# A change to a kernel

A Trainium2 kernel in raw Bass for eight cores. Each change is traced through the code before it is run; then its result is given, and at the end why.

## The inputs

From the reference program:

~~~python
kernel_name = 'mk_seq_preln_d1_jaxref_2048_480d27'
~~~

The reference program's inputs, by name, type and shape, before any split over the cores:

~~~text
L0_attn_u: float32 [1, 8192, 2048]
L0_attn_A_factors: float32 [8, 2, 2]
L0_attn_W_b_rank: float32 [2048, 64]
L0_attn_W_b_state: float32 [64, 256]
L0_attn_W_c_rank: float32 [256, 64]
L0_attn_W_c_model: float32 [64, 2048]
L0_attn_D_vec: float32 [2048]
L0_ffn_gate_w: int32 [8192, 2048]
L0_ffn_gate_scale: float32 [8192]
L0_ffn_up_w: int32 [8192, 2048]
L0_ffn_up_scale: float32 [8192]
L0_ffn_down_w: int32 [2048, 8192]
L0_ffn_down_scale: float32 [2048]
~~~

## The kernel

This version passes the check below. Parts that the changes do not touch are left out, as marked.

~~~python
import numpy as np
import concourse.bass as bass
import concourse.mybir as mybir
from concourse.bass_utils import run_bass_kernel_spmd
from contextlib import ExitStack
F32 = mybir.dt.float32
BF16 = mybir.dt.bfloat16
F16 = mybir.dt.float16
U8 = mybir.dt.uint8
AF = mybir.ActivationFunctionType
ALU = mybir.AluOpType
NCORE = 8
T = 1024
H = 512
KC = 16
D = 2048
NG = 4
NP = 8
UG = 3 * NP
NU = NG * UG
WB = NP * 128
NX = 8
NR = 3
NW = 3
EPS = 1e-5
LAG = 7
def build_nc():
    nc = bass.Bass("TRN2", target_bir_lowering=False)
    u_in = nc.dram_tensor("u_in", [D, T], F32, kind="ExternalInput")
    w_d = nc.dram_tensor("w_d", [NU, 128, 4 * WB], U8, kind="ExternalInput")
    wbr_d = nc.dram_tensor("wbr_d", [128, KC * 64], F32, kind="ExternalInput")
    wcmt_d = nc.dram_tensor("wcmt_d", [128, KC * 64], F32, kind="ExternalInput")
    wbs_d = nc.dram_tensor("wbs_d", [64, 256], F32, kind="ExternalInput")
    wcr_d = nc.dram_tensor("wcr_d", [128, 128], F32, kind="ExternalInput")
    wcm_d = nc.dram_tensor("wcm_d", [64, D], F32, kind="ExternalInput")
    dv_d = nc.dram_tensor("dv_d", [128, KC], F32, kind="ExternalInput")
    dvr_d = nc.dram_tensor("dvr_d", [1, D], F32, kind="ExternalInput")
    af_d = nc.dram_tensor("af_d", [1, 32], F32, kind="ExternalInput")
    gsc_d = nc.dram_tensor("gsc_d", [128, 64], F32, kind="ExternalInput")
    usc_d = nc.dram_tensor("usc_d", [128, 64], F32, kind="ExternalInput")
    dsc_d = nc.dram_tensor("dsc_d", [128, KC], F32, kind="ExternalInput")
    out_d = nc.dram_tensor("out_d", [D, T], F32, kind="ExternalOutput")
    ctx = ExitStack()
    sb = lambda name, shape, dt: ctx.enter_context(nc.sbuf_tensor(name, shape, dt))
    sem = lambda name: ctx.enter_context(nc.semaphore(name))
    with nc.sbuf_tensor("xln", [128, KC * T], BF16) as xln:
# ... lines 47 to 49 left out
    sbe = lambda name, shape, dt: early.enter_context(nc.sbuf_tensor(name, shape, dt))
    with nc.sbuf_tensor("xu", [128, 3 * T], F16) as xu:
        pass
    xsq = sbe("xsq", [128, 4 * T], BF16)
    t3c = sbe("t3c", [128, D], BF16)
    rows = sbe("rows", [35, T], F32)
    cf = sbe("cf", [128, 2 * T], F16)
    early.close()
# ... lines 58 to 63 left out
    p1_sb = sbe("p1_sb", [64, T], BF16)
    g2_sb = sbe("g2_sb", [128, T], BF16)
    e_sb = sbe("e_sb", [128, T], BF16)
    early.close()
    w2 = sb("w2", [128, 7 * WB], F16)
    w_sb = (w0, w1, w2)
    with nc.sbuf_tensor("x_sb", [128, KC * T], F32) as x_sb:
# ... lines 71 to 74 left out
    with nc.sbuf_tensor("wt_sb", [128, 8 * 64], BF16) as wt_sb:
# ... lines 76 to 78 left out
    q2_sb = sbe("q2_sb", [64, 256], F32)
    qt_sb = sbe("qt_sb", [128, 128], F32)
    wcr_sb = sbe("wcr_sb", [128, 128], F32)
    onesf = sbe("onesf", [128, 128], F32)
    ident = sbe("ident", [128, 128], F32)
    identb = sbe("identb", [128, 128], BF16)
    identh = sbe("identh", [128, 128], F16)
    wbr_f = sbe("wbr_f", [128, KC * 64], F32)
    wcm_f = sbe("wcm_f", [128, KC * 64], F32)
    wsum = sbe("wsum", [128, 64], F32)
    r2b = sbe("r2b", [128, T], BF16)
    early.close()
    ts0 = sb("ts0", [128, 4 * H], F32)
# ... lines 92 to 97 left out
    af_sb = sb("af_sb", [64, 32], F32)
    g_sb = sb("g_sb", [64, 128], BF16)
    m_sb = sb("m_sb", [64, 64], BF16)
    sel = sb("sel", [128, 2], BF16)
    wc = sb("wc", [128, KC * 4], BF16)
    dv_sb = sb("dv_sb", [128, KC], F32)
# ... lines 104 to 107 left out
    sm = sb("sm", [128, 12 * 8], F32)
    rcol = sb("rcol", [128, 3 * 8], BF16)
    t3x = sb("t3x", [128, T], BF16)
    t3w = sb("t3w", [65, D], BF16)
    zx = sb("zx", [65, T], BF16)
    r1b = sb("r1b", [128, T], BF16)
    xs = sb("xs", [128, T], F32)
    eps_sb = sb("eps_sb", [128, 1], F32)
    n128 = sb("n128", [128, 1], F32)
    bank = [ctx.enter_context(nc.psum_tensor(f"bank{i}", [128, T], F32)) for i in range(4)]
    PA, PQ, PX, PS = bank
    Y = (PX, PS)
    PB = ((bank[0][:, 0:H], bank[0][:, H:T], bank[1][:, 0:H], bank[1][:, H:T]),
# ... lines 121 to 134 left out
    zero_set = sem("zero_set")
    wt_zero = sem("wt_zero")
    bfly = sem("bfly")
    wbr_sum = sem("wbr_sum")
# ... lines 139 to 146 left out
    wdv_mm = sem("wdv_mm")
    wdv_cent = sem("wdv_cent")
    dvc_done = sem("dvc_done")
    dsum_done = sem("dsum_done")
    dsum_mm = sem("dsum_mm")
    ndm_done = sem("ndm_done")
    t3c_mm = sem("t3c_mm")
    t3c_cp = sem("t3c_cp")
    m_mm = sem("m_mm")
    m_cp = sem("m_cp")
    qt_mm = sem("qt_mm")
    qt_cp = sem("qt_cp")
    gw_mm = sem("gw_mm")
    gw_cp = sem("gw_cp")
    x_cast = sem("x_cast")
    x_sq = sem("x_sq")
# ... lines 163 to 165 left out
    p1s_cp = [sem("p1s_cp0"), sem("p1s_cp1")]
    rowa_cp = sem("rowa_cp")
    rowc_cp = sem("rowc_cp")
    g_mm = sem("g_mm")
    g2_cp = [sem("g2_cp0"), sem("g2_cp1")]
    zx_cp = sem("zx_cp")
    mg_mm = sem("mg_mm")
    e_done = sem("e_done")
    st_mm = sem("st_mm")
    es_mm = sem("es_mm")
    stat = sem("stat")
    var1 = sem("var1")
    ln_done = sem("ln_done")
    r_done = sem("r_done")
    var2 = sem("var2")
    rc_done = sem("rc_done")
    wt_done = sem("wt_done")
    r1_mm = sem("r1_mm")
    r1_cp = sem("r1_cp")
    r2_mm = sem("r2_mm")
    r2_cp = sem("r2_cp")
    sa_mm = sem("sa_mm")
    sx_mm = sem("sx_mm")
# ... lines 189 to 233 left out
    def xk(k, lo=0, hi=T):
        return x_sb[:, k * T + lo:k * T + hi]
    def tile8(a):
        return a.rearrange("p (t c) -> p t c", t=8)
    def sm8(i):
        return sm[:, i * 8:(i + 1) * 8]
    def res_chunk(n):
        gr, what, j = unit(n)
        ci = NP * gr + j - 1
        return ci if what == 0 and 0 <= ci < KC else None
    def xlnk(k, lo=0, hi=T):
        return xln[:, k * T + lo:k * T + hi]
    def xhk(k):
        return xh[:, k * T:(k + 1) * T]
    def half(hh):
        return hh * H, (hh + 1) * H
    def unit(n):
        gr, i = divmod(n + 2, UG)
        if i < 2 * NP:
            return gr, i % 2, i // 2
        return gr, 2, i - 2 * NP
    def c11_count(n):
        gr, what, j = unit(n)
        return 2 * NP * gr + (NP if what == 2 else 0) + j
    def pair_tiles(gr, j):
        return 2 * NP * gr + j, 2 * NP * gr + NP + j
    A11, A12, A22, S3, S1, S2, S4 = range(7)
    def wblk(n, b):
        return w_sb[(n + 2) % NW][:, b * WB:(b + 1) * WB]
    def wk(n, b, k):
        return w_sb[(n + 2) % NW][:, b * WB + k * 128:b * WB + (k + 1) * 128]
    B11, T3, B21, B22, T1, T2, T4 = range(7)
    def hk(b, j):
        return hb[:, (b * NP + j) * H:(b * NP + j + 1) * H]
    def xk16(b, k):
        if b < T1:
            o = ((b // 2) * NP + k) * T + (b % 2) * H
            return xh[:, o:o + H]
        o = ((b - T1) * NP + k) * H
        return xt[:, o:o + H]
    def xall(b):
        if b < T1:
            v = xh[:, (b // 2) * NP * T:(b // 2 + 1) * NP * T]
            v = v.rearrange("p (k s) -> p k s", s=T)
            return v[:, :, (b % 2) * H:(b % 2 + 1) * H]
        v = xt[:, (b - T1) * NP * H:(b - T1 + 1) * NP * H]
        return v.rearrange("p (k s) -> p k s", s=H)
    C11, U2, P1, U3 = range(4)
    def ts(n, i):
        return ts_sb[n % 2][:, i * H:(i + 1) * H]
    def sg(i):
        return sg_sb[:, i * H:(i + 1) * H]
    with nc.Block() as blk:
        @blk.sync
        def _(y):
            y.dma_start(wbr_f[:, :], wbr_d[:, :]).then_inc(wbr_in, 16)
            per = KC // NX
            for q in range(NX):
                y.dma_start(x_v[:, per * q:per * (q + 1), :],
                            u_v[:, per * q:per * (q + 1), :]).then_inc(x_in[q], 16)
                if q == 0:
                    y.dma_start(wcm_f[:, :], wcmt_d[:, :]).then_inc(wcm_in, 16)
            for u in range(NR):
                y.dma_start(raw_sb[u][:, :], w_d[u, :, :]).then_inc(raw_in[u], 16)
            for c in range(KC):
                y.wait_ge(x_in[c * NX // KC], 16)
                y.dma_start(out_v[:, c, :], xk(c)).then_inc(x1_st, 16)
# ... lines 301 to 327 left out
        def _(g):
            g.memset(t3c[64:128, :], 0.0).then_inc(zero_set, 1)
            g.wait_ge(zero_set, 1)
            g.memset(t3c[96:97, :], 1.0).then_inc(zero_set, 1)
            g.memset(rows[:, :], 0.0).then_inc(zero_set, 1)
            g.dma_start(gs_sb[:, :], gsc_d[:, :]).then_inc(scl_in, 16)
            g.dma_start(us_sb[:, :], usc_d[:, :]).then_inc(scl_in, 16)
            g.dma_start(ds_sb[:, :], dsc_d[:, :]).then_inc(scl_in, 16)
            g.wait_ge(ones_set, 1)
            g.wait_ge(zero_set, 3)
            g.affine_select(ident[:, :], onesf[:, :], pattern=[[1, 128]], base=0,
                            channel_multiplier=-1, compare_op=ALU.is_equal,
                            fill=0.0).then_inc(ident_set, 1)
            g.dma_start(t3c[64:65, :], dvr_d[:, :]).then_inc(t3c_in, 16)
            qs = (q0_sb, q1_sb)
            def butterfly(lvl):
                a, b = 1 << lvl, 128 >> lvl
                def v4(q):
                    return q[:, :].rearrange("p (a i b) -> p a i b", a=a, i=2, b=b)
                def fac(i):
                    col = lvl * 4 + 2 * i
                    f = af_sb[:, col:col + 2].unsqueeze(1).unsqueeze(3)
                    return f.to_broadcast([64, a, 2, b])
                src, dst, tmp = v4(qs[lvl % 2]), v4(qs[(lvl + 1) % 2]), v4(q2_sb)
                if lvl > 0:
                    g.wait_ge(bfly, 3 * lvl)
                g.tensor_mul(dst, src[:, :, 0:1, :].to_broadcast([64, a, 2, b]), fac(0)).then_inc(bfly, 1)
                g.tensor_mul(tmp, src[:, :, 1:2, :].to_broadcast([64, a, 2, b]), fac(1)).then_inc(bfly, 1)
                g.wait_ge(bfly, 3 * lvl + 2)
                g.tensor_add(dst, dst, tmp).then_inc(bfly, 1)
            g.wait_ge(af_in, 32)
            for lvl in range(8):
                butterfly(lvl)
            g.dma_start(t3w[0:64, :], wcm_d[:, :]).then_inc(t3w_in, 16)
            g.dma_start(t3w[64:65, :], dvr_d[:, :]).then_inc(t3w_in, 16)
            g.wait_ge(qt_mm, 1)
            g.memset(wt_sb[:, :], 0.0).then_inc(wt_zero, 1)
            g.wait_ge(raw_in[0], 16)
            for b in range(4):
                g.tensor_scalar_add(wblk(-2, b), raw_sb[0][:, b * WB:(b + 1) * WB],
                                    -128.0).then_inc(conv0[0], 1)
            g.wait_ge(x1_st, 16 * KC)
            for n in range(NU - 3):
                gr, what, c = unit(n)
                ci = res_chunk(n)
                if ci is not None:
# ... lines 374 to 392 left out
        def _(t):
            t.wait_ge(ones_set, 1)
            t.wait_ge(wbr_sum, 1)
            t.matmul(PS[:, 0:64], onesf[:, :], wsum[:, :], start=True, stop=True).then_inc(wbr_mm, 1)
            def wcm_mean():
                t.wait_ge(wcm_sum, 1)
                t.matmul(PS[:, H:H + 64], onesf[:, :], wsum[:, :],
                         start=True, stop=True).then_inc(wcm_mm, 1)
            def wdv_mean():
                t.wait_ge(dsum_done, 2)
                t.matmul(PS[:, 64:66], onesf[:, :], dsum[:, :],
                         start=True, stop=True).then_inc(dsum_mm, 1)
                t.wait_ge(wdv_sum, 1)
                t.matmul(PS[:, H + 64:H + 128], onesf[:, :], wsum[:, :],
                         start=True, stop=True).then_inc(wdv_mm, 1)
            def t3c_tiles(half_of):
                t.wait_ge(idents_cp, 2)
                t.wait_ge(wq1_done, 1)
                t.wait_ge(ndm_done, 1)
                t.wait_ge(wdv_cent, 1)
                if half_of > 0:
                    t.wait_ge(t3c_cp, half_of)
                for i in range(8):
                    k = 8 * half_of + i
                    mm = t.matmul(PS[0:64, i * 128:(i + 1) * 128], wb[:, k * 128 + 64:(k + 1) * 128],
                                  identb[:, :], start=True, stop=True)
                mm.then_inc(t3c_mm, 1)
            def gram():
                t.wait_ge(t3c_cp, 2)
                for k in range(KC):
                    w = wb[:, k * 128 + 64:(k + 1) * 128]
                    mm = t.matmul(PS[0:64, 0:64], w, w, start=(k == 0), stop=(k == KC - 1))
                mm.then_inc(m_mm, 1)
            def state_t():
                t.wait_ge(ident_set, 1)
                t.wait_ge(bfly, 24)
                t.matmul(PS[:, H:H + 64], q0_sb[:, 0:128], ident[0:64, 0:64],
                         start=True, stop=True)
                t.matmul(PS[:, H + 64:H + 128], q0_sb[:, 128:256], ident[0:64, 0:64],
                         start=True, stop=True).then_inc(qt_mm, 1)
            def state_g():
                t.wait_ge(att_in, 16)
                t.wait_ge(qt_cp, 1)
                t.matmul(PS[0:64, H:H + 64], qt_sb[:, 0:64], wcr_sb[:, 0:64],
                         start=True, stop=False)
                t.matmul(PS[0:64, H:H + 64], qt_sb[:, 64:128], wcr_sb[:, 64:128],
                         start=False, stop=True).then_inc(gw_mm, 1)
            def pass_b(k):
                for hh in range(2):
                    lo, hi = half(hh)
                    mm = t.matmul(PQ[:, lo:hi], wb[:, k * 128:(k + 1) * 128], xlnk(k, lo, hi),
                                  start=(k == 0), stop=(k == KC - 1))
                mm.then_inc(b_mm, 1)
            for k in range(KC):
                st, sp = (k == 0), (k == KC - 1)
                sq = (k % 4) * T
                t.wait_ge(x_cast, k + 1)
                if k == 0:
                    t.wait_ge(wbr_cent, 1)
                    t.wait_ge(dvc_done, 4)
                if k == LAG:
                    t.wait_ge(wdv_cent, 1)
                for hh in range(2):
                    lo, hi = half(hh)
                    mm = t.matmul(PA[:, lo:hi], wa[:, k * 128:(k + 1) * 128], xlnk(k, lo, hi),
                                  start=st, stop=sp)
                mm.then_inc(a_mm, 1)
                t.wait_ge(x_sq, k + 1)
                for hh in range(2):
                    lo, hi = half(hh)
                    mm = t.matmul(PX[0:3, lo:hi], wc[:, k * 4:k * 4 + 3], xsq[:, sq + lo:sq + hi],
                                  start=st, stop=sp)
                mm.then_inc(c_mm, 1)
                if k == 1:
                    wcm_mean()
                if k == 5:
                    wdv_mean()
                if k == 7:
                    t3c_tiles(0)
                if k == 9:
                    t3c_tiles(1)
                if k == 11:
                    gram()
                if k == 12:
                    state_t()
                if k == 14:
                    state_g()
                if k >= LAG:
                    pass_b(k - LAG)
            for k in range(KC - LAG, KC - 5):
                pass_b(k)
            t.wait_ge(gw_cp, 2)
            t.wait_ge(m_cp, 1)
            for hh in range(2):
                lo, hi = half(hh)
                t.wait_ge(p1s_cp[hh], 1)
                t.matmul(PS[:, lo:hi], g_sb[:, :], p1_sb[:, lo:hi],
                         start=True, stop=True).then_inc(g_mm, 1)
            for k in range(KC - 5, KC):
                pass_b(k)
            for hh in range(2):
                lo, hi = half(hh)
                t.wait_ge(g2_cp[hh], 1)
                t.matmul(PQ[0:64, lo:hi], m_sb[:, :], g2_sb[0:64, lo:hi], start=False, stop=True,
                         skip_group_check=True).then_inc(mg_mm, 1)
            t.wait_ge(rowa_cp, 1)
            t.wait_ge(rowc_cp, 1)
            for i in range(8):
                mm = t.matmul(PA[:, i * 35:(i + 1) * 35], rows[:, i * 128:(i + 1) * 128],
                              ident[0:35, 0:35], start=True, stop=True)
            mm.then_inc(st_mm, 1)
            t.wait_ge(e_done, 2)
            for i in range(8):
                mm = t.matmul(PA[:, H + i * 2:H + i * 2 + 2], e_sb[:, i * 128:(i + 1) * 128],
                              sel[:, :], start=True, stop=True)
            mm.then_inc(es_mm, 1)
            def spread(ps, of, mm_sem):
                for i in range(8):
                    mm = t.matmul(ps[:, i * 128:(i + 1) * 128], of(i), identb[:, :],
                                  start=True, stop=True)
                    if i == 3:
                        mm.then_inc(mm_sem, 1)
                mm.then_inc(mm_sem, 1)
            def idle_work(n):
                for i in range(n):
                    t.matmul(PA[:, 0:H], identb[:, :], xlnk(i, 0, H), start=True, stop=True)
            t.wait_ge(rc_done, 1)
            spread(PQ, lambda i: rcol[:, i:i + 1].to_broadcast([128, 128]), r1_mm)
            idle_work(6)
            t.wait_ge(rc_done, 2)
            spread(PX, lambda i: rcol[:, 8 + i:9 + i].to_broadcast([128, 128]), r2_mm)
            t.wait_ge(wt_done, 1)
            spread(PS[0:64, :], lambda i: rcol[:, 16 + i:17 + i].to_broadcast([128, 64]), sa_mm)
            t.wait_ge(wt_done, 3)
            spread(PS[64:128, :], lambda i: wt_sb[:, i * 64:(i + 1) * 64], sx_mm)
            idle_work(12)
            t.wait_ge(t3c_in, 16)
            def ymm(k):
                t.wait_ge(xu_done, k + 1)
                if k == 0:
                    t.wait_ge(t3x_done, 3)
                    t.wait_ge(r2_cp, 2)
                if k >= 2:
                    t.wait_ge(xln_done, k - 1)
                for hh in range(2):
                    lo, hi = half(hh)
                    t.matmul(Y[k % 2][:, lo:hi], t3c[0:97, k * 128:(k + 1) * 128], t3x[0:97, lo:hi],
                             start=True, stop=False)
                    mm = t.matmul(Y[k % 2][:, lo:hi], identh[:, :],
                                  xu[:, (k % 3) * T + lo:(k % 3) * T + hi], start=False, stop=True)
                mm.then_inc(y_mm, 1)
            def std(k, u):
                for i in range(4):
                    lo, hi = half(i % 2)
                    b = (A11, A12, S3, A22)[2 * (i // 2) + k // NP]
                    mm = t.matmul(PB[u][i], wk(u - 2, b, k % NP), xh[:, k * T + lo:k * T + hi],
                                  start=(k == 0), stop=(k == KC - 1))
                    if k == KC - 1:
                        mm.then_inc((std_gate, std_up)[u], 1)
                return mm
            for k in range(KC + 1):
                if k < KC:
                    ymm(k)
                if k >= 1:
                    t.wait_ge(xln_done, k)
                    if k == 1:
                        t.wait_ge(conv0[0], 4)
                        t.wait_ge(r1_cp, 2)
                    std(k - 1, 0)
            t.wait_ge(conv0[1], 4)
            for k in range(KC):
                mm = std(k, 1)
                if k == NP - 1:
                    mm.then_inc(std_half, 1)
            for n in range(NU - 2):
                gr, what, j = unit(n)
                BA, BB, BC, BD = PB[n % 2]
# ... lines 570 to 617 left out
                for k in range(NP):
                    mm = t.matmul(BA, wk(n, A12, k), mv(B21, k), start=False, stop=(k == NP - 1),
                                  skip_group_check=True)
                mm.then_inc(p2_mm, 1)
                ci = res_chunk(n)
                if ci is not None:
# ... lines 624 to 628 left out
                    for hh in range(2):
                        lo, hi = half(hh)
                        t.matmul(PB[(n + 1 + hh) % 2][1], t3w[:, ci * 128:(ci + 1) * 128],
                                 zx[:, lo:hi], start=True, stop=True).then_inc(res_mm, 1)
                t.wait_ge(u3_done, n + 1)
                if fresh:
# ... lines 635 to 637 left out
                for k in range(NP):
                    mm = t.matmul(BD, wk(n, A22, k), mv(T4, k), start=False, stop=(k == NP - 1),
                                  skip_group_check=True)
                mm.then_inc(p4_mm, 1)
                t.wait_ge(c22_done, n + 1)
                t.wait_ge(s_done, 4 * n + 4)
                for k in range(NP):
                    mm = t.matmul(BC, wk(n, S4, k), mv(B22, k), start=False, stop=(k == NP - 1),
                                  skip_group_check=True)
                mm.then_inc(p3_mm, 1)
        @blk.scalar
        def _(s):
            s.dma_start(dv_sb[:, :], dv_d[:, :]).then_inc(dv_in, 16)
            s.dma_start(af_sb[:, :], af_d[0:1, :].to_broadcast([64, 32])).then_inc(af_in, 16)
            s.dma_start(q0_sb[:, :], wbs_d[:, :]).then_inc(af_in, 16)
            s.dma_start(wcr_sb[:, :], wcr_d[:, :]).then_inc(att_in, 16)
            s.wait_ge(ones_set, 3)
            for k in range(KC):
                s.wait_ge(x_in[k * NX // KC], 16)
                if k >= 4:
                    s.wait_ge(c_mm, k - 3)
                s.activation(xsq[:, (k % 4) * T:(k % 4 + 1) * T], xk(k),
                             AF.Square).then_inc(x_sq, 1)
                if k in (9, 11):
                    i = (k - 9) // 2
                    s.wait_ge(t3c_mm, i + 1)
                    s.copy(t3c[0:64, i * T:(i + 1) * T], PS[0:64, :]).then_inc(t3c_cp, 1)
            def convert0(b):
                s.wait_ge(raw_in[1], 16)
                s.activation(wblk(-1, b), raw_sb[1][:, b * WB:(b + 1) * WB], AF.Identity,
                             bias=n128[:, :]).then_inc(conv0[1], 1)
            def rstd(i, var_sem):
                s.wait_ge(var_sem, 1)
                s.activation(sm8(8 + i), sm8(3 if i == 0 else 7), AF.Ln,
                             bias=eps_sb[:, :]).then_inc(ln_done, 1)
                s.wait_ge(ln_done, i + 1)
                s.activation(sm8(10 + i), sm8(8 + i), AF.Exp, scale=-0.5).then_inc(r_done, 1)
            s.wait_ge(a_mm, KC)
            s.copy(p1_sb[:, 0:H], PA[0:64, 0:H]).then_inc(p1s_cp[0], 1)
            s.wait_ge(p1s_cp[1], 1)
            s.copy(rows[0:3, :], PA[64:67, :]).then_inc(rowa_cp, 1)
            s.wait_ge(g_mm, 1)
            s.copy(g2_sb[:, 0:H], PS[:, 0:H]).then_inc(g2_cp[0], 1)
            rstd(0, var1)
            for hh in range(2):
                lo, hi = half(hh)
                s.wait_ge(r1_mm, hh + 1)
                s.copy(r1b[:, lo:hi], PQ[:, lo:hi]).then_inc(r1_cp, 1)
            rstd(1, var2)
            s.wait_ge(r2_mm, 1)
            s.copy(r2b[:, 0:H], PX[:, 0:H]).then_inc(r2_cp, 1)
            s.wait_ge(sx_mm, 2)
            s.copy(t3x[64:128, :], PS[64:128, :]).then_inc(t3x_done, 1)
            for k in range(KC):
                s.wait_ge(y_mm, k + 1)
                s.copy(xhk(k), Y[k % 2][:, :]).then_inc(xln_done, 1)
                if k == 1:
                    s.copy(zx[0:64, :], g2_sb[0:64, :]).then_inc(zx_cp, 1)
                if k == 4:
                    s.activation(zx[64:65, :], rows[0:1, :], AF.Identity, scale=-1.0).then_inc(zx_cp, 1)
                if k % 4 == 3:
                    convert0(k // 4)
            s.wait_ge(scl_in, 48)
            s.wait_ge(x1_st, 16 * KC)
            def convert(n, b):
                if b == 0:
                    s.wait_ge(raw_in[(n + 2) % NR], 16 * ((n + 2) // NR + 1))
                    if n >= NW:
                        s.wait_ge(p3_mm, n - NW + 1)
                    elif n == 1:
                        s.wait_ge(std_gate, 4)
                    elif n == 2:
                        s.wait_ge(std_up, 4)
                s.activation(w_sb[(n + 2) % NW][:, b * WB:(b + 2) * WB],
                             raw_sb[(n + 2) % NR][:, b * WB:(b + 2) * WB], AF.Identity,
                             bias=n128[:, :]).then_inc(conv, 1)
# ... lines 714 to 722 left out
            for n in range(NU - 2):
                gr, what, j = unit(n)
                BA = PB[n % 2][0]
                s.wait_ge(p1_mm, n + 1)
                if n >= 2:
# ... lines 728 to 731 left out
                    if pwhat == 2:
                        s.wait_ge(out_st[n % 2], 32 * (4 * pgr + pj // 2 + 1))
                s.copy(ts(n, P1), BA).then_inc(p1_cp, 1)
                if n + 2 < NU - 2:
                    convert(n + 2, 0)
# ... lines 737 to 758 left out
        def _(v):
            v.memset(onesf[:, :], 1.0).then_inc(ones_set, 1)
            v.memset(eps_sb[:, :], EPS)
            v.memset(n128[:, :], -128.0)
            v.memset(sel[:, :], 0.0)
            wa_v = wa[:, :].rearrange("p (k r) -> p k r", r=128)
            wb_v = wb[:, :].rearrange("p (k r) -> p k r", r=128)
# ... lines 766 to 769 left out
            v.drain()
            v.memset(sel[0:64, 0:1], 2.0 / D)
            v.memset(sel[64:128, 1:2], 1.0 / D)
            v.memset(wa_v[:, :, 64:65], 1.0 / D)
            v.memset(wc_v[:, :, 0:1], 1.0 / D)
            v.drain().then_inc(ones_set, 2)
            def stack_sum(src, sem_of):
                v.tensor_reduce(wsum[:, :], src[:, :].rearrange("p (k r) -> p r k", r=64),
                                axis=mybir.AxisListType.X, op=ALU.add).then_inc(sem_of, 1)
            def centre(dst, src, lo, sem_of):
                v.scalar_tensor_tensor(dst, PS[:, lo:lo + 64].unsqueeze(1).to_broadcast([128, KC, 64]),
                                       -1.0 / D, src, ALU.mult, ALU.add).then_inc(sem_of, 1)
            def cast(k):
                v.wait_ge(x_in[k * NX // KC], 16)
                v.tensor_copy(xlnk(k), xk(k)).then_inc(x_cast, 1)
# ... lines 785 to 795 left out
                                op=ALU.add).then_inc(dsum_done, 1)
            v.wait_ge(wbr_mm, 1)
            centre(wa_v[:, :, 0:64], wbr_v, 0, wbr_cent)
            v.wait_ge(ident_set, 1)
            v.tensor_copy(identb[:, :], ident[:, :]).then_inc(idents_cp, 1)
            v.tensor_copy(identh[:, :], ident[:, :]).then_inc(idents_cp, 1)
            cast(0)
            cast(1)
            v.wait_ge(wcm_in, 16)
            stack_sum(wcm_f, wcm_sum)
            cast(2)
            v.wait_ge(wcm_mm, 1)
            centre(wcm_v, wcm_v, H, wcm_cent)
            cast(3)
            v.wait_ge(wcm_cent, 1)
            v.tensor_copy(wb_v[:, :, 64:128], wcm_v).then_inc(wq1_done, 1)
            v.wait_ge(wq1_done, 1)
            v.tensor_mul(wcm_v, wcm_v,
                         dv_sb[:, :].unsqueeze(2).to_broadcast([128, KC, 64])).then_inc(wdv_done, 1)
            cast(4)
            v.wait_ge(wdv_done, 1)
            stack_sum(wcm_f, wdv_sum)
            cast(5)
            v.wait_ge(dsum_mm, 1)
            v.tensor_scalar_mul(ndm[:, :], PS[:, 64:66], -1.0).then_inc(ndm_done, 1)
            v.wait_ge(wdv_mm, 1)
            centre(wb_v[:, :, 0:64], wcm_v, H + 64, wdv_cent)
            for k in range(6, KC):
                cast(k)
                if k == 13:
                    v.wait_ge(m_mm, 1)
                    v.tensor_scalar_mul(m_sb[:, :], PS[0:64, 0:64], 0.5).then_inc(m_cp, 1)
                if k == 14:
                    v.wait_ge(qt_mm, 1)
                    v.tensor_copy(qt_sb[:, :], PS[:, H:H + 128]).then_inc(qt_cp, 1)
            v.wait_ge(gw_mm, 1)
            for i in range(2):
                v.tensor_copy(g_sb[:, i * 64:(i + 1) * 64], PS[0:64, H:H + 64]).then_inc(gw_cp, 1)
            v.wait_ge(a_mm, KC)
            v.tensor_copy(p1_sb[:, H:T], PA[0:64, H:T]).then_inc(p1s_cp[1], 1)
            v.wait_ge(c_mm, KC)
            v.tensor_copy(rows[32:35, :], PX[0:3, :]).then_inc(rowc_cp, 1)
            v.wait_ge(g_mm, 2)
            v.tensor_copy(g2_sb[:, H:T], PS[:, H:T]).then_inc(g2_cp[1], 1)
            for hh in range(2):
                lo, hi = half(hh)
                v.wait_ge(g2_cp[hh], 1)
                v.wait_ge(mg_mm, hh + 1)
                v.tensor_mul(e_sb[:, lo:hi], PQ[:, lo:hi], g2_sb[:, lo:hi]).then_inc(e_done, 1)
            m0, e1, e2, s0, f1, f2 = [tile8(st6[:, :])[:, :, i] for i in (0, 1, 2, 32, 33, 34)]
            tok = PA[:, H:H + 16].rearrange("p (t c) -> p t c", t=8)
            gyy, gxy = tok[:, :, 0], tok[:, :, 1]
            zm, v1, vv, r1, r2 = sm8(1), sm8(3), sm8(7), sm8(10), sm8(11)
            a0, a1, a2, a3 = sm8(0), sm8(4), sm8(5), sm8(6)
            mu, mr = sm8(2), sm8(6)
            def after(i):
                v.wait_ge(stat, i)
            v.wait_ge(st_mm, 1)
            v.tensor_copy(st6[:, :], PA[:, 0:280]).then_inc(stat, 1)
            after(1)
            v.tensor_mul(a0, m0, m0).then_inc(stat, 1)
# ... lines 857 to 869 left out
            after(7)
            v.tensor_mul(a2, a2, m0).then_inc(stat, 1)
            after(9)
            v.tensor_sub(a1, f1, a1).then_inc(stat, 1)
            after(10)
            v.tensor_sub(a2, f2, a2).then_inc(stat, 1)
            v.wait_ge(es_mm, 1)
            after(11)
            v.tensor_add(a1, gxy, a1).then_inc(stat, 1)
            after(12)
            v.tensor_sub(a2, a2, a3).then_inc(stat, 1)
            v.wait_ge(r_done, 1)
            v.tensor_copy(rcol[:, 0:8], r1).then_inc(rc_done, 1)
            after(14)
            v.tensor_add(a2, gyy, a2).then_inc(stat, 1)
            v.tensor_mul(mu, zm, r1).then_inc(stat, 1)
            after(15)
            v.tensor_mul(vv, a2, r1).then_inc(stat, 1)
            v.tensor_mul(mr, m0, r1).then_inc(stat, 1)
            after(17)
            v.scalar_tensor_tensor(vv, a1, 2.0, vv, ALU.mult, ALU.add).then_inc(stat, 1)
            after(16)
            v.tensor_add(mu, mu, m0).then_inc(stat, 1)
            after(19)
            v.tensor_mul(vv, vv, r1).then_inc(stat, 1)
            after(21)
            v.wait_ge(var1, 1)
            v.tensor_add(vv, vv, v1).then_inc(stat, 1)
            after(22)
            v.tensor_scalar_max(vv, vv, 0.0).then_inc(var2, 1)
            v.wait_ge(r1_cp, 2)
            def coef(k):
                v.tensor_scalar(cf[:, (k % 2) * T:(k % 2 + 1) * T], r1b[:, :], dv_sb[:, k:k + 1], 1.0,
                                ALU.mult, ALU.add).then_inc(cf_done, 1)
            def xuk(k):
                return xu[:, (k % 3) * T:(k % 3 + 1) * T]
            coef(0)
            v.wait_ge(r_done, 2)
            v.tensor_copy(rcol[:, 8:16], r2).then_inc(rc_done, 1)
            v.tensor_mul(rcol[:, 16:24], r1, r2).then_inc(wt_done, 1)
            wt_v = tile8(wt_sb[:, :])
            v.wait_ge(wt_zero, 1)
            v.scalar_tensor_tensor(wt_v[:, :, 0:1], mr.unsqueeze(2), -1.0, r2.unsqueeze(2),
                                   ALU.mult, ALU.mult).then_inc(wt_done, 1)
            v.scalar_tensor_tensor(wt_v[:, :, 32:33], mu.unsqueeze(2), -1.0, r2.unsqueeze(2),
                                   ALU.mult, ALU.mult).then_inc(wt_done, 1)
            v.wait_ge(r2_mm, 2)
            v.tensor_copy(r2b[:, H:T], PX[:, H:T]).then_inc(r2_cp, 1)
            v.wait_ge(r2_cp, 2)
            v.tensor_mul(xuk(0), xlnk(0), r2b[:, :]).then_inc(xr_done, 1)
            for hh in range(2):
                lo, hi = half(hh)
                v.wait_ge(sa_mm, hh + 1)
                v.tensor_mul(t3x[0:64, lo:hi], PS[0:64, lo:hi],
                             g2_sb[0:64, lo:hi]).then_inc(t3x_done, 1)
            for k in range(1, KC + 1):
                if k < KC:
                    if k >= 3:
                        v.wait_ge(y_mm, k - 2)
                    v.tensor_mul(xuk(k), xlnk(k), r2b[:, :]).then_inc(xr_done, 1)
                    if k >= 2:
                        v.wait_ge(xu_done, k - 1)
# ... lines 932 to 936 left out
            def x_sum(o, a, op, b):
                v.tensor_tensor(xall(o), xall(a), xall(b), op).then_inc(xt_done, 1)
            def w_s1(n):
                v.wait_ge(conv, 2 * (n + 1))
                v.tensor_add(wblk(n, S1), wblk(n, S3), wblk(n, A22)).then_inc(s_done, 1)
            def w_s3(n):
                v.tensor_sub(wblk(n, S3), wblk(n, A11), wblk(n, S3)).then_inc(s_done, 1)
            def w_s2(n):
                v.wait_ge(s_done, 4 * n + 1)
                v.tensor_sub(wblk(n, S2), wblk(n, S1), wblk(n, A11)).then_inc(s_done, 1)
            def w_s4(n):
                v.wait_ge(s_done, 4 * n + 3)
                v.tensor_sub(wblk(n, S4), wblk(n, A12), wblk(n, S2)).then_inc(s_done, 1)
            def h_tile(o, j, src, m, i):
                v.scalar_tensor_tensor(hk(o, j), src, us_sb[:, m:m + 1], sg(i),
                                       ALU.mult, ALU.mult).then_inc(h_done, 1)
            def h_sums(gr, j):
                n0 = NP * gr + j
                v.wait_ge(h_done, 4 * (n0 + 1))
                v.tensor_sub(hk(T1, j), hk(T3, j), hk(B11, j)).then_inc(t_done, 1)
                v.tensor_sub(hk(T3, j), hk(B22, j), hk(T3, j)).then_inc(t_done, 1)
                v.wait_ge(t_done, 4 * n0 + 1)
                v.tensor_sub(hk(T2, j), hk(B22, j), hk(T1, j)).then_inc(t_done, 1)
                v.wait_ge(t_done, 4 * n0 + 3)
                v.tensor_sub(hk(T4, j), hk(B21, j), hk(T2, j)).then_inc(t_done, 1)
# ... lines 962 to 980 left out
            def last_add(o, src, c, sem_of):
                v.scalar_tensor_tensor(sg(o), src, ds_sb[:, c:c + 1], sg(o),
                                       ALU.mult, ALU.add).then_inc(sem_of, 1)
            def last_unit(n):
                BA, BB, BC, BD = PB[n % 2]
# ... lines 986 to 1006 left out
            for n in range(NU - 2):
                gr, what, j = unit(n)
                BA, BB, BC, BD = PB[n % 2]
# ... lines 1010 to 1051 left out
                if ci is not None:
                    v.wait_ge(xs_in, 16 * (ci + 1))
                    for hh in range(2):
                        lo, hi = half(hh)
                        v.wait_ge(res_mm, 2 * ci + hh + 1)
                        v.scalar_tensor_tensor(xs[:, lo:hi], xs[:, lo:hi], dv_sb[:, ci:ci + 1],
# ... lines 1058 to 1067 left out
                if ci is not None:
                    for hh in range(2):
                        lo, hi = half(hh)
                        v.wait_ge(res_rd, 2 * ci + hh + 1)
                        v.tensor_mul(xs[:, lo:hi], xs[:, lo:hi], r1b[:, lo:hi]).then_inc(res_done, 1)
                if what == 1:
                    v.wait_ge(silu_done, 3 * (hb_n - 1) + 3)
# ... lines 1075 to 1079 left out
_NC_CACHE = None
def kernel(L0_attn_u, L0_attn_A_factors, L0_attn_W_b_rank, L0_attn_W_b_state,
# ... lines 1082 to 1090 left out
    def lobyte(a):
        return np.ascontiguousarray(
            a.view(np.uint8).reshape(a.shape + (4,))[..., 0])
    def blocks(a, rows, rows2, lo, mid, hi):
        def blk(r, lo, hi):
            return a[r * 128:(r + 1) * 128, lo:hi].reshape(128, NP, 128).transpose(2, 1, 0)
        four = [blk(rows, lo, mid), blk(rows, mid, hi), blk(rows2, mid, hi), blk(rows2, lo, mid)]
        return np.stack(four, axis=1).reshape(128, 4 * WB)
    gate, up, down = lobyte(gate), lobyte(up), lobyte(down)
# ... lines 1100 to 1105 left out
        lo = 2 * WB * gr
# ... lines 1107 to 1125 left out
    if _NC_CACHE is None:
        _NC_CACHE = build_nc()
# ... lines 1128 to 1144 left out
~~~

## The check

Each version is built for the chip and then run in the instruction-level simulator with its race detector on. The run must end, and the outputs must be finite and agree with the reference within bounds. A version can fail by a data race, a semaphore race, a deadlock, NaN or inf, wrong values, a read of memory that it has not written, or a refusal by the build. The simulator fills memory that was never written with NaN and refuses most reads of bytes that still belong to an earlier tile.

## Change 1, to the kernel above

~~~diff
--- before.py
+++ after.py
@@ -23,7 +23,7 @@
 NR = 3
 NW = 3
 EPS = 1e-5
-LAG = 7
+BK = 11
 def build_nc():
     nc = bass.Bass("TRN2", target_bir_lowering=False)
     u_in = nc.dram_tensor("u_in", [D, T], F32, kind="ExternalInput")
@@ -291,7 +291,7 @@
             for q in range(NX):
                 y.dma_start(x_v[:, per * q:per * (q + 1), :],
                             u_v[:, per * q:per * (q + 1), :]).then_inc(x_in[q], 16)
-                if q == 0:
+                if q == 1:
                     y.dma_start(wcm_f[:, :], wcmt_d[:, :]).then_inc(wcm_in, 16)
             for u in range(NR):
                 y.dma_start(raw_sb[u][:, :], w_d[u, :, :]).then_inc(raw_in[u], 16)
@@ -360,10 +360,11 @@
                 butterfly(lvl)
             g.dma_start(t3w[0:64, :], wcm_d[:, :]).then_inc(t3w_in, 16)
             g.dma_start(t3w[64:65, :], dvr_d[:, :]).then_inc(t3w_in, 16)
-            g.wait_ge(qt_mm, 1)
-            g.memset(wt_sb[:, :], 0.0).then_inc(wt_zero, 1)
             g.wait_ge(raw_in[0], 16)
             for b in range(4):
+                if b == 2:
+                    g.wait_ge(qt_mm, 1)
+                    g.memset(wt_sb[:, :], 0.0).then_inc(wt_zero, 1)
                 g.tensor_scalar_add(wblk(-2, b), raw_sb[0][:, b * WB:(b + 1) * WB],
                                     -128.0).then_inc(conv0[0], 1)
             g.wait_ge(x1_st, 16 * KC)
@@ -426,6 +427,7 @@
             def state_t():
                 t.wait_ge(ident_set, 1)
                 t.wait_ge(bfly, 24)
+                t.wait_ge(t3c_cp, 2)
                 t.matmul(PS[:, H:H + 64], q0_sb[:, 0:128], ident[0:64, 0:64],
                          start=True, stop=True)
                 t.matmul(PS[:, H + 64:H + 128], q0_sb[:, 128:256], ident[0:64, 0:64],
@@ -450,8 +452,6 @@
                 if k == 0:
                     t.wait_ge(wbr_cent, 1)
                     t.wait_ge(dvc_done, 4)
-                if k == LAG:
-                    t.wait_ge(wdv_cent, 1)
                 for hh in range(2):
                     lo, hi = half(hh)
                     mm = t.matmul(PA[:, lo:hi], wa[:, k * 128:(k + 1) * 128], xlnk(k, lo, hi),
@@ -463,49 +463,46 @@
                     mm = t.matmul(PX[0:3, lo:hi], wc[:, k * 4:k * 4 + 3], xsq[:, sq + lo:sq + hi],
                                   start=st, stop=sp)
                 mm.then_inc(c_mm, 1)
-                if k == 1:
+                if k == 3:
                     wcm_mean()
-                if k == 5:
+                if k == 7:
                     wdv_mean()
-                if k == 7:
+                if k >= BK:
+                    if k == BK:
+                        t.wait_ge(wdv_cent, 1)
+                    pass_b(2 * (k - BK))
+                    pass_b(2 * (k - BK) + 1)
+                if k == 12:
                     t3c_tiles(0)
-                if k == 9:
-                    t3c_tiles(1)
-                if k == 11:
-                    gram()
-                if k == 12:
-                    state_t()
-                if k == 14:
-                    state_g()
-                if k >= LAG:
-                    pass_b(k - LAG)
-            for k in range(KC - LAG, KC - 5):
-                pass_b(k)
+            bk = 2 * (KC - BK)
+            t3c_tiles(1)
+            pass_b(bk)
+            pass_b(bk + 1)
+            state_t()
+            pass_b(bk + 2)
+            state_g()
+            pass_b(bk + 3)
+            gram()
             t.wait_ge(gw_cp, 2)
-            t.wait_ge(m_cp, 1)
             for hh in range(2):
                 lo, hi = half(hh)
                 t.wait_ge(p1s_cp[hh], 1)
                 t.matmul(PS[:, lo:hi], g_sb[:, :], p1_sb[:, lo:hi],
                          start=True, stop=True).then_inc(g_mm, 1)
-            for k in range(KC - 5, KC):
-                pass_b(k)
-            for hh in range(2):
-                lo, hi = half(hh)
-                t.wait_ge(g2_cp[hh], 1)
-                t.matmul(PQ[0:64, lo:hi], m_sb[:, :], g2_sb[0:64, lo:hi], start=False, stop=True,
-                         skip_group_check=True).then_inc(mg_mm, 1)
             t.wait_ge(rowa_cp, 1)
             t.wait_ge(rowc_cp, 1)
             for i in range(8):
                 mm = t.matmul(PA[:, i * 35:(i + 1) * 35], rows[:, i * 128:(i + 1) * 128],
                               ident[0:35, 0:35], start=True, stop=True)
             mm.then_inc(st_mm, 1)
-            t.wait_ge(e_done, 2)
-            for i in range(8):
-                mm = t.matmul(PA[:, H + i * 2:H + i * 2 + 2], e_sb[:, i * 128:(i + 1) * 128],
-                              sel[:, :], start=True, stop=True)
-            mm.then_inc(es_mm, 1)
+            for k in range(bk + 4, KC):
+                pass_b(k)
+            t.wait_ge(m_cp, 1)
+            for hh in range(2):
+                lo, hi = half(hh)
+                t.wait_ge(g2_cp[hh], 1)
+                t.matmul(PQ[0:64, lo:hi], m_sb[:, :], g2_sb[0:64, lo:hi], start=False, stop=True,
+                         skip_group_check=True).then_inc(mg_mm, 1)
             def spread(ps, of, mm_sem):
                 for i in range(8):
                     mm = t.matmul(ps[:, i * 128:(i + 1) * 128], of(i), identb[:, :],
@@ -513,14 +510,19 @@
                     if i == 3:
                         mm.then_inc(mm_sem, 1)
                 mm.then_inc(mm_sem, 1)
+            t.wait_ge(rc_done, 1)
+            spread(PX, lambda i: rcol[:, i:i + 1].to_broadcast([128, 128]), r1_mm)
+            t.wait_ge(e_done, 2)
+            for i in range(8):
+                mm = t.matmul(PA[:, H + i * 2:H + i * 2 + 2], e_sb[:, i * 128:(i + 1) * 128],
+                              sel[:, :], start=True, stop=True)
+            mm.then_inc(es_mm, 1)
             def idle_work(n):
                 for i in range(n):
                     t.matmul(PA[:, 0:H], identb[:, :], xlnk(i, 0, H), start=True, stop=True)
-            t.wait_ge(rc_done, 1)
-            spread(PQ, lambda i: rcol[:, i:i + 1].to_broadcast([128, 128]), r1_mm)
             idle_work(6)
             t.wait_ge(rc_done, 2)
-            spread(PX, lambda i: rcol[:, 8 + i:9 + i].to_broadcast([128, 128]), r2_mm)
+            spread(PQ, lambda i: rcol[:, 8 + i:9 + i].to_broadcast([128, 128]), r2_mm)
             t.wait_ge(wt_done, 1)
             spread(PS[0:64, :], lambda i: rcol[:, 16 + i:17 + i].to_broadcast([128, 64]), sa_mm)
             t.wait_ge(wt_done, 3)
@@ -531,7 +533,7 @@
                 t.wait_ge(xu_done, k + 1)
                 if k == 0:
                     t.wait_ge(t3x_done, 3)
-                    t.wait_ge(r2_cp, 2)
+                    t.wait_ge(r1_cp, 2)
                 if k >= 2:
                     t.wait_ge(xln_done, k - 1)
                 for hh in range(2):
@@ -557,7 +559,7 @@
                     t.wait_ge(xln_done, k)
                     if k == 1:
                         t.wait_ge(conv0[0], 4)
-                        t.wait_ge(r1_cp, 2)
+                        t.wait_ge(r2_cp, 2)
                     std(k - 1, 0)
             t.wait_ge(conv0[1], 4)
             for k in range(KC):
@@ -658,10 +660,6 @@
                     s.wait_ge(c_mm, k - 3)
                 s.activation(xsq[:, (k % 4) * T:(k % 4 + 1) * T], xk(k),
                              AF.Square).then_inc(x_sq, 1)
-                if k in (9, 11):
-                    i = (k - 9) // 2
-                    s.wait_ge(t3c_mm, i + 1)
-                    s.copy(t3c[0:64, i * T:(i + 1) * T], PS[0:64, :]).then_inc(t3c_cp, 1)
             def convert0(b):
                 s.wait_ge(raw_in[1], 16)
                 s.activation(wblk(-1, b), raw_sb[1][:, b * WB:(b + 1) * WB], AF.Identity,
@@ -672,8 +670,13 @@
                              bias=eps_sb[:, :]).then_inc(ln_done, 1)
                 s.wait_ge(ln_done, i + 1)
                 s.activation(sm8(10 + i), sm8(8 + i), AF.Exp, scale=-0.5).then_inc(r_done, 1)
+            def t3c_copy(i):
+                s.wait_ge(t3c_mm, i + 1)
+                s.copy(t3c[0:64, i * T:(i + 1) * T], PS[0:64, :]).then_inc(t3c_cp, 1)
+            t3c_copy(0)
             s.wait_ge(a_mm, KC)
             s.copy(p1_sb[:, 0:H], PA[0:64, 0:H]).then_inc(p1s_cp[0], 1)
+            t3c_copy(1)
             s.wait_ge(p1s_cp[1], 1)
             s.copy(rows[0:3, :], PA[64:67, :]).then_inc(rowa_cp, 1)
             s.wait_ge(g_mm, 1)
@@ -682,10 +685,10 @@
             for hh in range(2):
                 lo, hi = half(hh)
                 s.wait_ge(r1_mm, hh + 1)
-                s.copy(r1b[:, lo:hi], PQ[:, lo:hi]).then_inc(r1_cp, 1)
+                s.copy(r1b[:, lo:hi], PX[:, lo:hi]).then_inc(r1_cp, 1)
             rstd(1, var2)
             s.wait_ge(r2_mm, 1)
-            s.copy(r2b[:, 0:H], PX[:, 0:H]).then_inc(r2_cp, 1)
+            s.copy(r2b[:, 0:H], PQ[:, 0:H]).then_inc(r2_cp, 1)
             s.wait_ge(sx_mm, 2)
             s.copy(t3x[64:128, :], PS[64:128, :]).then_inc(t3x_done, 1)
             for k in range(KC):
@@ -799,49 +802,44 @@
             v.wait_ge(ident_set, 1)
             v.tensor_copy(identb[:, :], ident[:, :]).then_inc(idents_cp, 1)
             v.tensor_copy(identh[:, :], ident[:, :]).then_inc(idents_cp, 1)
-            cast(0)
-            cast(1)
+            for k in range(4):
+                cast(k)
             v.wait_ge(wcm_in, 16)
             stack_sum(wcm_f, wcm_sum)
-            cast(2)
+            cast(4)
             v.wait_ge(wcm_mm, 1)
             centre(wcm_v, wcm_v, H, wcm_cent)
-            cast(3)
+            cast(5)
             v.wait_ge(wcm_cent, 1)
             v.tensor_copy(wb_v[:, :, 64:128], wcm_v).then_inc(wq1_done, 1)
             v.wait_ge(wq1_done, 1)
             v.tensor_mul(wcm_v, wcm_v,
                          dv_sb[:, :].unsqueeze(2).to_broadcast([128, KC, 64])).then_inc(wdv_done, 1)
-            cast(4)
+            cast(6)
             v.wait_ge(wdv_done, 1)
             stack_sum(wcm_f, wdv_sum)
-            cast(5)
+            cast(7)
+            cast(8)
+            cast(9)
             v.wait_ge(dsum_mm, 1)
             v.tensor_scalar_mul(ndm[:, :], PS[:, 64:66], -1.0).then_inc(ndm_done, 1)
             v.wait_ge(wdv_mm, 1)
             centre(wb_v[:, :, 0:64], wcm_v, H + 64, wdv_cent)
-            for k in range(6, KC):
+            for k in range(10, KC):
                 cast(k)
-                if k == 13:
-                    v.wait_ge(m_mm, 1)
-                    v.tensor_scalar_mul(m_sb[:, :], PS[0:64, 0:64], 0.5).then_inc(m_cp, 1)
-                if k == 14:
-                    v.wait_ge(qt_mm, 1)
-                    v.tensor_copy(qt_sb[:, :], PS[:, H:H + 128]).then_inc(qt_cp, 1)
-            v.wait_ge(gw_mm, 1)
-            for i in range(2):
-                v.tensor_copy(g_sb[:, i * 64:(i + 1) * 64], PS[0:64, H:H + 64]).then_inc(gw_cp, 1)
             v.wait_ge(a_mm, KC)
             v.tensor_copy(p1_sb[:, H:T], PA[0:64, H:T]).then_inc(p1s_cp[1], 1)
             v.wait_ge(c_mm, KC)
             v.tensor_copy(rows[32:35, :], PX[0:3, :]).then_inc(rowc_cp, 1)
+            v.wait_ge(qt_mm, 1)
+            v.tensor_copy(qt_sb[:, :], PS[:, H:H + 128]).then_inc(qt_cp, 1)
+            v.wait_ge(gw_mm, 1)
+            for i in range(2):
+                v.tensor_copy(g_sb[:, i * 64:(i + 1) * 64], PS[0:64, H:H + 64]).then_inc(gw_cp, 1)
+            v.wait_ge(m_mm, 1)
+            v.tensor_scalar_mul(m_sb[:, :], PS[0:64, 0:64], 0.5).then_inc(m_cp, 1)
             v.wait_ge(g_mm, 2)
             v.tensor_copy(g2_sb[:, H:T], PS[:, H:T]).then_inc(g2_cp[1], 1)
-            for hh in range(2):
-                lo, hi = half(hh)
-                v.wait_ge(g2_cp[hh], 1)
-                v.wait_ge(mg_mm, hh + 1)
-                v.tensor_mul(e_sb[:, lo:hi], PQ[:, lo:hi], g2_sb[:, lo:hi]).then_inc(e_done, 1)
             m0, e1, e2, s0, f1, f2 = [tile8(st6[:, :])[:, :, i] for i in (0, 1, 2, 32, 33, 34)]
             tok = PA[:, H:H + 16].rearrange("p (t c) -> p t c", t=8)
             gyy, gxy = tok[:, :, 0], tok[:, :, 1]
@@ -873,13 +871,18 @@
             v.tensor_sub(a1, f1, a1).then_inc(stat, 1)
             after(10)
             v.tensor_sub(a2, f2, a2).then_inc(stat, 1)
+            v.wait_ge(r_done, 1)
+            v.tensor_copy(rcol[:, 0:8], r1).then_inc(rc_done, 1)
+            for hh in range(2):
+                lo, hi = half(hh)
+                v.wait_ge(g2_cp[hh], 1)
+                v.wait_ge(mg_mm, hh + 1)
+                v.tensor_mul(e_sb[:, lo:hi], PQ[:, lo:hi], g2_sb[:, lo:hi]).then_inc(e_done, 1)
             v.wait_ge(es_mm, 1)
             after(11)
             v.tensor_add(a1, gxy, a1).then_inc(stat, 1)
             after(12)
             v.tensor_sub(a2, a2, a3).then_inc(stat, 1)
-            v.wait_ge(r_done, 1)
-            v.tensor_copy(rcol[:, 0:8], r1).then_inc(rc_done, 1)
             after(14)
             v.tensor_add(a2, gyy, a2).then_inc(stat, 1)
             v.tensor_mul(mu, zm, r1).then_inc(stat, 1)
@@ -914,7 +917,7 @@
             v.scalar_tensor_tensor(wt_v[:, :, 32:33], mu.unsqueeze(2), -1.0, r2.unsqueeze(2),
                                    ALU.mult, ALU.mult).then_inc(wt_done, 1)
             v.wait_ge(r2_mm, 2)
-            v.tensor_copy(r2b[:, H:T], PX[:, H:T]).then_inc(r2_cp, 1)
+            v.tensor_copy(r2b[:, H:T], PQ[:, H:T]).then_inc(r2_cp, 1)
             v.wait_ge(r2_cp, 2)
             v.tensor_mul(xuk(0), xlnk(0), r2b[:, :]).then_inc(xr_done, 1)
             for hh in range(2):
~~~

### Trace

1. Hunks in order.
- `LAG` becomes `BK = 11`; only PE's code used it in the printed lines.
- The `wcm_f` load goes after x chunk 1.
- gpsimd: the `qt_mm` wait and the `wt_sb` memset move between `conv0` blocks 1 and 2.
- `state_t` gains `t3c_cp >= 2`.
- PE loop: `wcm_mean` at k=3, `wdv_mean` at k=7, two `pass_b` per trip from k=11, `t3c_tiles(0)` at k=12. `t3c_tiles(1)`, `state_t`, `state_g` and `gram` move after the loop. Banks PS and PQ.
- PE tail: the `m_cp` wait moves below the `g_mm` and `st_mm` matmuls. `es_mm` comes after the r1 spread. r1 goes to PX and r2 to PQ.
- `ymm` waits `r1_cp`; the first `std` waits `r2_cp`.
- scalar: t3c copies move after the squares; r1b reads PX, r2b reads PQ.
- vector: casts reordered; `qt_sb`, `g_sb`, `m_sb` copies after `rows[32:35]`; `e_sb` products after `rc_done`; r2b upper half from PQ.

2. Early stalls: does vector block PE with the new cast order? PE at k=3 needs `x_cast` 4, which `cast(0..3)` give before the `wcm_in` wait. `wcm_mean` then waits `wcm_sum`, issued before `cast(4)`. Vector's `wcm_mm` wait after `cast(4)` is met by k=3. At k=7 PE needs `x_cast` 8 from `cast(7)`, issued after `stack_sum(wcm_f, wdv_sum)`. Vector waits `dsum_mm` after `cast(9)`, which the k=7 trip supplies. At k=11 PE needs `x_cast` 12, and vector has issued the `wdv_cent` centre before `cast(10)`. The later `wcm_f` load is on the same list of unconditional DMAs. No cycle arises.

3. Is `wsum` overwritten while PE reads it? Vector waits `wbr_mm` before the `wcm` sum and `wcm_mm` before the `wdv` sum. Each overwrite follows the matmul that read the old value.

4. `pass_b` coverage. k=11..15 gives indices 0,1 up to 8,9. `bk = 10`, then 10, 11, 12, 13 singly, then `range(14, 16)`. All 16 occur once in order, with start at 0 and stop at 15. Operand `xlnk(9)` at k=15 was cast long before. The lower 64 columns of `wb` come from `wdv_cent`, the upper from `wq1_done`, which vector waited for earlier on that chain. PQ is sound here.

5. gpsimd: does `conv0` need the wait it lost for blocks 0 and 1? The `qt_mm` wait shields `q0_sb`, which `state_t` reads, from the `wt_sb` memset; the memset keeps the wait. `wblk(-2, 0)` and `wblk(-2, 1)` are in `w0`, whose allocation lines are left out, so their address cannot be checked. `qt_mm` is produced with no wait on `conv0`, so no deadlock.

6. PS around t3c. `t3c_tiles(0)` at k=12 writes `PS[0:64, 0:T]`; it waits `ndm_done` (reader of the low bank) and `wdv_cent` (reader of the high bank). Scalar finishes its squares (square 15 needs `c_mm` 12, from k=11), then `t3c_copy(0)` gives `t3c_cp` 1. `t3c_tiles(1)` waits for exactly that. Scalar then waits `a_mm` 16, copies half of `p1_sb`, and `t3c_copy(1)` gives 2. `state_t` writes `PS[:, H:H+128]` in the high bank, and the added `t.wait_ge(t3c_cp, 2)` closes that overwrite.

7. PS high bank: `qt_sb` is copied after `qt_mm`, PE waits `qt_cp` 1, then `state_g` writes `PS[0:64, H:H+64]` and raises `gw_mm`. Vector reads that twice, giving `gw_cp` 2. PE waits `gw_cp` 2 before the g matmuls. The high half is ordered.

8. PS low bank: `gram()` writes `PS[0:64, 0:64]` with start at k=0 and stop at k=15, raising `m_mm`. The reader is vector's `v.wait_ge(m_mm, 1)` followed by `v.tensor_scalar_mul(m_sb[:, :], PS[0:64, 0:64], 0.5).then_inc(m_cp, 1)`. What does PE do next in that bank? Its next lines are `t.wait_ge(gw_cp, 2)`, then for hh=0 `t.wait_ge(p1s_cp[hh], 1)`, then `t.matmul(PS[:, lo:hi], g_sb[:, :], p1_sb[:, lo:hi], start=True, ...)` with lo=0, hi=512. That writes all 128 partitions of the low bank, columns 0 to 511, over the gram.

9. Does any remaining wait put the m_sb read before that write? `gw_cp` reaches 2 at the two `g_sb` copies, which vector issues before it waits `m_mm`. `p1s_cp[0]` is scalar's copy of `p1_sb`, before `t3c_copy(1)`. Neither follows the m_sb read. The deleted `t.wait_ge(m_cp, 1)` stood just here; it now stands after `pass_b(15)`, below the write. So the read and the write are unordered.

10. How it runs: `g_sb` copies can finish while PE is in `pass_b(13)` and the 16 gram matmuls, so the g matmul may follow gram at once, while vector is just released by `m_mm`. The Trainium skill's PSUM page says that a TensorE write and a VectorE read in one bank and quadrant at once are a collision, not arbitrated, and that guarding goes by bank and quadrant. Here even the same bytes overlap, so `m_sb` can take products of g instead of the gram.

11. Remaining places. `st_mm` writes PA low after `rowa_cp`, which follows both `p1_sb` copies (`p1s_cp[1]` is waited by scalar). r1 into PX: its old reader `rows[32:35]` is closed by `rowc_cp`. r2 into PQ: `e_sb` reads are closed by `t.wait_ge(e_done, 2)`. `ymm(0)` into PX is closed by `r1_cp` 2; `std` into PA and PQ by `r2_cp` 2.

12. Late cycle check: vector raises `rc_done` 1 from `r_done`, before waiting `mg_mm`; PE issues mg before waiting `rc_done`. Scalar's `rstd(0, var1)` depends on vector's `var1`, issued in left-out lines. The printed chain shows no loop.

13. Weighing: the one fault is the low half of PS, written by the first g matmul while vector's `m_sb` read of the gram is ordered after `m_mm` only. It is unordered on every schedule, so the race detector should meet it; wrong `m_sb` values would be a consequence seen later. The forecast is a data race in bank PS.

Verdict before the run: it fails with a data race (chance of passing: 4 in 100).

### Result

The version failed with a data race.

~~~text
PsumBankConflict: PSUM bank conflict (core 0): DVE READ(bank3) and the earlier PE WRITE(bank3) both use PSUM bank 6, partitions 0-31, and nothing orders them: the earlier instruction is PE instruction #133 and engine DVE is only synchronized with PE instructions through #132.
Prior Instruction I-764 :  PE Matmult out=[dt.float32@bank3_set:[[1024, 128], [1, 512]]] in=[dt.bfloat16@p1_sb_set:[[1024, 64], [1, 512]], dt.bfloat16@g_sb_set:[[128, 64], [1, 128]]] start_tensor_calc=True stop_tensor_calc=True tile_size=(64, 128) tile_position=(0, 0)  update:S[g_mm]++1
Current Instruction I-8855 : DVE TensorScalarPtr out=[dt.bfloat16@m_sb_set:[[64, 64], [1, 64]]] in=[dt.float32@bank3_set:[[1024, 64], [1, 64]], 0.5] op0=AluOpType.mult reverse0=False op1=AluOpType.bypass reverse1=False apply_transpose=False is_tensor_scalar_addr=False is_scalar_tensor_tensor=False is_tensor_tensor_scan=False negate_second_output=False  update:S[m_cp]++1
~~~

## Trying a fix

Steps 8 and 9 found this fault. I-764, PE instruction #133, is the first g matmul into bank3 columns 0 to 511, PSUM bank 6. I-8855 is the m_sb read, synchronized through #132, where m_mm orders it. The m_cp wait has to stand before #133.

~~~diff
--- before.py
+++ after.py
@@ -485,4 +485,5 @@
             gram()
             t.wait_ge(gw_cp, 2)
+            t.wait_ge(m_cp, 1)
             for hh in range(2):
                 lo, hi = half(hh)
@@ -498,5 +499,4 @@
             for k in range(bk + 4, KC):
                 pass_b(k)
-            t.wait_ge(m_cp, 1)
             for hh in range(2):
                 lo, hi = half(hh)
~~~

With the wait moved up, the m_sb read completes before the first g matmul, and the later mg matmuls stay covered. No cycle arises: m_cp needs m_mm, already issued by gram, and vector's earlier waits on qt_mm and gw_mm are met too. The other printed bank reuses are ordered. The remaining risk is a hidden overlap of w0 with an early buffer, since two conv0 blocks now run before the qt_mm wait. Chance of passing: 87 in 100.

The patched version passed the check.

The run confirms that the patched version passes in the simulator (it was not run on a chip). The patch cures the fault. It gives up one part of the change, the late place of the `m_cp` wait: PE again holds both g matmuls until vector has copied `m_sb`. The code shows no further place to mend. The forecast's overlap of `w0` was a stated risk resting on left-out lines; no objection came from it.

## Why change 1 failed

A TensorE write and a VectorE read of one PSUM bank and quadrant must be ordered. The rule stands in the message and in the Trainium skill's PSUM page, which says that the hardware does not arbitrate. Before the change, the `gw_cp` wait (vector then copied `m_sb` before `g_sb`) and the `m_cp` wait, both ahead of the g matmuls, each gave that order; the change moved both the `m_sb` copy and the `m_cp` wait. A chip could be harmed too: `m_sb` could take g products or collided data (not run).

The trace in hindsight. The forecast was right, and steps 8 and 9 decided it. Step 10's thought that PE could write before vector reads is borne out: the message calls the PE write the earlier one. Step 5 rested on the left-out allocation of `w0`, and step 12 on the left-out lines around `var1`. The failing run stopped at this conflict, so it settles neither. The patched version leaves those lines as they were and passes, which suggests that the checker had no objection there, on the simulator only.

To carry over. When a change moves a wait on a copy's semaphore later in a TensorE queue, list every write it used to precede into the bank and quadrants that the copy reads, and check that each is still ordered after the copy, by another wait or by a chain of waits. A wait kept only before the copied value's use does not by itself protect the bank the value was read from against writes that stand ahead of that wait.
